# A change to a kernel

A Trainium2 kernel in Tile. Each change is traced through the code before it is run; then its result is given, and at the end why.

## The inputs

The reference program's inputs, by name, type and shape:

~~~text
x: float32 [16, 256, 320]
ctx_2048: float32 [16, 256, 512]
fside_S_0: float32 [256]
L0_xattn_Wq: float32 [320, 320]
L0_xattn_Wk: float32 [512, 320]
L0_xattn_Wv: float32 [512, 320]
L0_xattn_Wk_ip: float32 [512, 320]
L0_xattn_Wv_ip: float32 [512, 320]
L0_xattn_Wout: float32 [320, 320]
L0_xattn_bout: float32 [320]
L1_xattn_W_q: float32 [320, 320]
L1_xattn_W_k: float32 [512, 320]
L1_xattn_W_v: float32 [512, 320]
L1_xattn_W_k_ip: float32 [512, 320]
L1_xattn_W_v_ip: float32 [512, 320]
L1_xattn_W_out: float32 [320, 320]
L1_xattn_b_out: float32 [320]
~~~

## The kernel

This version passes the check below. Parts that the changes do not touch are left out, as marked.

~~~python
from contextlib import ExitStack
import concourse.bass as bass
import concourse.tile as tile
from concourse import mybir
from concourse.masks import make_identity
from concourse._compat import with_exitstack
F32 = mybir.dt.float32
FR = mybir.dt.float32r
AF = mybir.ActivationFunctionType
ALU = mybir.AluOpType
AX = mybir.AxisListType
PSUM = bass.MemoryType.PSUM
DRAM = bass.MemoryType.DRAM
B = 16
S = 256
H = 20
HP = 24
D = 16
CP = 384
E = 512
T0 = 77
NIP = 4
BI = B * NIP
T1 = S - NIP
DUP = S // 2 - NIP
SCALE = 0.25
EPS2 = 1e-24
NG = H // 4
KS0 = 127
KS1 = 50
XROW = 48
CH = H * D
SIZES = dict(RAW=2, KST=2, NP=4, NR=4, CTA=2, CTB=2, WB=4, M=2)
NS = B * NG
LEAD = 4
def RAMP(t):
    return t if t < -5 or t > 3 else (t + 5) * 0.375
PINNED = {getattr(mybir.EngineType, e) for e in ("PE",)}
BANKS = {"T": 2, "P": 1, "X": 3}
# ... lines 40 to 67 left out
):
    nc = tc.nc
    f = lambda ap: ap.bitcast(F32)
    mm = nc.tensor.matmul
    def dma(out, in_):
        return nc.sync.dma_start(*(f(ap) if ap.dtype == FR else ap for ap in (out, in_)))
    const = ctx.enter_context(tc.tile_pool(name="const", bufs=1))
    dram = ctx.enter_context(tc.tile_pool(name="dram", bufs=1, space=DRAM))
    ps = ctx.enter_context(tc.tile_pool(name="ps", bufs=2, space=PSUM))
    sb = ctx.enter_context(tc.tile_pool(name="sb", bufs=2))
    turns = []
    def bank(tag="X"):
        turn = turns.pop(0) if turns and tag == "X" else "X"
        return own(turn) if turn != "X" else ps.tile([128, 512], F32, tag=tag, name=tag, bufs=BANKS[tag])
    whole = ps.tile([128, 1024], F32, tag="S0", name="S", bufs=1)
    kept = {t: [0] + [ps.tile([128, 512], F32, tag=f"{t}{i}", name=t, bufs=1) for i in range(BANKS[t])] for t in "TP"}
    def own(tag):
        n, *ring = kept[tag]
        kept[tag][0] += 1
        return ring[n % len(ring)]
    def scores(kept=False):
        s = whole if kept else ps.tile([128, 1024], F32, tag="S", name="S", bufs=1)
        return s.rearrange("p (h t) -> p h t", h=4)
    words, slots = {"ctb": 1024, "cta": 1024, "raw": 512, "rawc": 512, "both": 2 * (S - T0), "kb": 936, "si": 256, "sp": 128, "wC": 2 * 4 * (H * D + NIP), "mt": S, "mx": 2, "tmp": (NG + 1) * 48, "kst": 4 * S, "rs": 2 * S, "P": 4 * S}, {}
    def buf(tag, shape, dtype=F32, bufs=1, name=None):
        if tag in ("wB", "wD", "vr", "raw"):
            return sb.tile(shape, dtype, tag=tag, name=name or tag, bufs=bufs)
        size = 1
        for d in shape[1:]:
            size *= d
        if tag not in slots:
            slots[tag] = [0, dtype] + [const_tile([128, max(size, words.get(tag, 0))], f"{tag}_{i}", dtype) for i in range(bufs)]
        n, kind, *ring = slots[tag]
        assert kind == dtype and len(ring) == bufs, tag
        slots[tag][0] += 1
        t = ring[n % bufs][: shape[0], :size]
        names = "abcd"[: len(shape) - 1]
        if len(names) > 1:
            t = t.rearrange(f"p ({' '.join(names)}) -> p {' '.join(names)}", **dict(zip(names, shape[1:])))
        return t
    def const_tile(shape, tag, dtype=F32):
        return const.tile(shape, dtype, tag=tag, name=tag)
    kd = [dram.tile([B // 2, 3, CH, 2, S], F32, name="kd0"), dram.tile([B, 3, CH, 1, S], F32, name="kd1")]
    vipd = dram.tile([BI, CP], F32, name="vipd")
    x1d = dram.tile([B, CP, S], F32, name="x1d")
# ... lines 113 to 115 left out
    tmask = const_tile([128, 7], "tmask")
    anchors, written = {}, [True]
    def queued(inst, *behind):
        if written[0]:
            return inst
        for other in behind or [anchors.get(inst.ins.engine)]:
            if other is not None:
                tc.add_manual_dep(
                    inst.ins, other.ins.name, mybir.DependencyInfo(mybir.DependencyClass.NoSync, mybir.DependencyReason.DATA), reason="order"
                )
        return inst
    def anchor(inst):
        anchors[inst.ins.engine] = inst
        return inst
    def halves(hi, lo, src, eng=nc.vector, loaded=False):
        order = queued if loaded else lambda inst: inst
        if len(hi.shape) != len(src.shape):
            src = src.rearrange("p (d h) -> p d h", d=D)[:, :, :H]
        order(nc.scalar.copy(hi, src))
        for i, (to, *at) in enumerate(lo if isinstance(lo, list) else [(lo,)]):
            at = (slice(None), *at)
            order((nc.gpsimd if i and loaded else eng).tensor_sub(to, src[at], f(hi)[at]))
    def rounded(w, heads=True):
        hi, last, lo = w[:, :CH], w[:, CH : CH + 64], w[:, CH + 64 :]
        if not heads:
            return hi, [(lo[:, :256], slice(0, 256)), (last, slice(256, CH))]
        view = lambda t: t.rearrange("p (d h) -> p d h", h=H)
        return view(hi), [
            (view(lo), slice(0, 13)),
            (last[:, :4], 12, slice(16, H)),
            (view(last[:, 4:]), slice(13, D)),
        ]
    def columns(s, m):
        at = m * 128 if not s else CH + 64 + m * 128
        return slice(at, at + 128)
    def rows(w, k):
        return w[k * 128 : (k + 1) * 128]
    def in_turn(parts, wait, tag="raw", eng=nc.vector, later=False):
        ahead, parts, tags = [], list(parts), tag.split()
        for i in range(len(parts) + 1):
            if len(tags) > 1:
                new = () if i else range(len(parts))
            else:
                new = range(i + 1 if i else 0, min(i + 2, len(parts)))
            if i:
                halves(*ahead.pop(0), eng, wait)
            for j in new:
                src, hi, lo = parts[j]
                raw = buf(tags[j // 2 % len(tags)], [128, 512], bufs=2)
                shape = src.shape
                raw = raw[:, : shape[1]] if len(shape) == 2 else raw.rearrange("p (k n) -> p k n", k=shape[1])
                (queued if later else lambda inst: inst)(dma(raw, src))
                ahead.append((hi, lo, raw))
            if wait:
                yield
    def weights(w_d, tag, half=None, wait=0, raw="raw"):
        n = w_d.shape[1]
        kt = w_d.shape[0] // 128
        w = buf(tag, [128, kt, 2 * CH + 4], FR)
        heads = tag != "wF"
        yield from in_turn([(rows(w_d, k)[:, : n if heads else CH], *rounded(w[:, k], heads)) for k in range(kt)], wait, raw)
        if half is not None:
            nc.vector.tensor_scalar_mul(w[:, 2, CH : 2 * CH], f(w[:, 2, CH : 2 * CH]), half)
        return lambda s, k, m: w[:, k, columns(s, m)]
    def weights_by_column(w_d, wait=0, raw="raw"):
        parts = [buf("wB", [128, 2, 4, 128], FR, bufs=SIZES["WB"]) for m in range(3)]
        src = w_d.rearrange("(k p) n -> p k n", p=128)
        yield from in_turn([(src[:, :, m * 128 : (m + 1) * 128], w[:, 0], w[:, 1]) for m, w in enumerate(parts)], wait, raw)
        return lambda s, k, m: parts[m.start // 128][:, s, k]
    def weights_by_row(w_d, wait=0, raw="raw"):
        parts = [buf("wB", [128, 2 * CH + 4], FR, bufs=SIZES["WB"]) for k in range(4)]
        yield from in_turn([(rows(w_d, k), *rounded(w)) for k, w in enumerate(parts)], wait, raw)
        return lambda s, k, m: parts[k][:, columns(s, m)]
    def prod(out, lhs, rhs, kt):
        terms = [(k, a, b) for k in range(kt) for a, b in ((0, 0), (0, 1), (1, 0))]
        first = last = None
        for i, (k, a, b) in enumerate(terms):
            last = mm(out, lhs(a, k), rhs(b, k), start=i == 0, stop=i == len(terms) - 1)
            first = first or last
        return first, last
    def prod_m(out, w, m, rhs, kt):
        if m < 2:
            prod(out, lambda s, k: w(s, k, m), rhs, kt)
            return out
        for i in range(2 * kt):
            mm(out, w(0, i // 2, 2), rhs(i % 2, i // 2), start=i == 0, stop=i == 2 * kt - 1)
        return out
    def evacuate(hi, lo, out, m):
        if m < 2:
            return halves(hi, lo, out)
        hi, lo = hi[:64], lo[:64]
        both = buf("both", list(hi.shape), bufs=2)
        nc.scalar.copy(hi, out[:64])
        nc.scalar.copy(both, out[64:])
        nc.vector.tensor_sub(out[:64], out[:64], f(hi))
        nc.vector.tensor_add(lo, out[:64], both)
    def context(b, n, wait=0):
        tiles, parts = [], []
        for k in range(0, 4, 3 - n):
            src = cT_d[:, b * S : (b + n) * S].rearrange("(k p) t -> p k t", p=128)[:, k : k + 3 - n]
            ct = buf("cta" if n == 1 or k < 2 else "ctb", [128, 2, 512], FR, bufs=SIZES["CTA" if n == 1 or k < 2 else "CTB"], name="ct")
            split = lambda t: t.rearrange("p (k t) -> p k t", t=n * S)
            parts.append((src, split(ct[:, 0]), split(ct[:, 1])))
            tiles.append(ct)
        yield from in_turn(parts, wait, "rawc raw" if b == 2 and n == 2 else "rawc", nc.gpsimd if wait and b != 2 else nc.vector, n == 2 and b > 2)
        if n == 2:
            return lambda s, k: tiles[k][:, s].rearrange("p (b t) -> p b t", b=2)
        return lambda s, k: tiles[k // 2][:, s, (k % 2) * S : (k % 2 + 1) * S]
    def split(src, neg, eng, tag):
        hl = buf(tag, [128, 5, S], FR)
        order = queued if tag == "hq" else lambda inst: inst
        order(nc.scalar.copy(hl[:, 0:3], src))
        order(eng.tensor_sub(hl[:, 3:5], src[:, 0:2], f(hl[:, 0:2])))
        order(nc.vector.scalar_tensor_tensor(hl[:, 2], f(hl[:, 2]), neg, src[:, 2], op0=ALU.mult, op1=ALU.add))
        return hl
    ct = [buf(t, [128, 2, 512], FR, bufs=2, name="ct") for t in ("cta", "cta", "ctb", "ctb")]
    ct0 = {0: lambda s, k, tiles=ct: tiles[k][:, s].rearrange("p (b t) -> p b t", b=2)}
    wkt = buf("wA", [128, 4, 2 * CH + 4], FR)
    wk0 = lambda s, k, m: wkt[:, k, columns(s, m)]
    wqt = buf("wE", [128, 3, 2 * CH + 4], FR)
    wkit = [buf("wB", [128, 2 * CH + 4], FR, bufs=SIZES["WB"]) for k in range(4)]
    wki0 = lambda s, k, m: wkit[k][:, columns(s, m)]
    x0 = buf("xq", [128, 3, S])
    wvt, wvit = buf("wC", [128, 2, 4, 320], FR), [buf("wD", [128, 2, 2, 320], FR, bufs=2) for j in range(2)]
    wv0, wvi0 = [lambda s, k: wvt[:, s, k]], [lambda s, k: wvit[k // 2][:, s, k % 2]]
    wq, wo = [lambda s, k, m: wqt[:, k, columns(s, m)]], []
# ... lines 242 to 250 left out
    qs = [const_tile([128, 4, S], f"qs{i}", FR) for i in range(SIZES["NR"])]
    ks = [const_tile([128, 4, S], f"ks{i}", FR) for i in range(SIZES["NR"])]
    V0W, V1W = 17, 22
    vr = [buf("vr", [128, 3, H * V0W + 16], bufs=3) for i in range(3)]
    vcols = lambda v, w: v[:, :, : H * w].rearrange("p t (h e) -> p t h e", e=w)
    mk = const_tile([128, 8], "mk")
    bo = const_tile([128, 2, 3], "bo")
    zone = const_tile([128, 32], "zone")
    hsn = const_tile([128, 3, 8, 2, 16], "hsn")
    def constants():
        nc.vector.memset(zone, 0.0)
        nc.vector.memset(zone[:, 21:22], 1.0)
        for i in range(SIZES["NR"]):
            nc.gpsimd.memset(f(ks[i]), 0.0)
        nc.gpsimd.memset(f(buf("q", [128, 2, 3, S], FR))[64:, :, 2], 0.0)
        for v in vr:
            nc.gpsimd.memset(v[:, :, H * V0W :], 0.0)
            nc.gpsimd.memset(vcols(v, V0W)[:, 2, :, 16], 1.0)
    def marks():
        for v in vr:
            for t in range(2):
                nc.gpsimd.tensor_copy(vcols(v, V0W)[:, t, :, 16], tmask[:, t : t + 1].to_broadcast([128, H]))
    def fields():
        ind0 = buf("nt", [128, 2, 8, 32], bufs=2, name="ind0").rearrange("p a f c -> p (a f c)")[:2, :S]
        dma(ind0, ind0_d)
        yield
        ind0r = buf("mt", [8, S], FR, name="ind0r")[:2]
        nc.scalar.copy(ind0r, ind0)
        yield
        for i in range(SIZES["NR"]):
            dma(ks[i][XROW + T0 : KS0], ind0r.unsqueeze(1).to_broadcast([2, 4, S]))
        yield
    rn = const_tile([128, BI], "rn")
    kip = const_tile([128, 2, 3, BI], "kip", FR)
    def keys_out(d, m, kst, b=slice(None)):
        rows = slice(m * 128, min(m * 128 + 128, CH))
        n = rows.stop - rows.start
        for r, s in ((slice(0, 2), 0), (slice(2, 3), 1)):
            src = kst[:n, s, b].rearrange("p b t -> p (b t)").unsqueeze(1)
            dma(d[r, rows, b].rearrange("r p b t -> p r (b t)"), src.to_broadcast([n, r.stop - r.start, src.shape[2]]))
    kts = {}
    def keys0(c):
        if c not in ct0:
# ... lines 294 to 296 left out
            get("m0t", 2 * c - 1)
            ct0[c] = yield from tiles
        ct = ct0[c]
        kt = kts[c] = buf("kb", [128, 3, 2, 2, T0 + 1], FR, name="kt")
        for m in range(3):
            kst = buf("kst", [128, 2, 2, S], FR, bufs=SIZES["KST"])
            for w, lo, hi, a, z in ((wk0, 0, T0 + 1, 0, T0), (wki0, T0 - 1, S, T0, S)):
                kp = bank()[:, : 2 * (hi - lo)].rearrange("p (b t) -> p b t", b=2)
                prod_m(kp, w, m, lambda s, k: ct(s, k)[:, :, lo:hi], 4)
                n = 64 if m == 2 else 128
                evacuate(kst[:, 0, :, a:z], kst[:, 1, :, a:z], kp[:, :, a - lo : z - lo], m)
                if a:
                    keys_out(kd[0][c], m, kst)
                else:
                    nc.gpsimd.tensor_copy(kt[:n, m, :, :, :T0], f(kst[:n, :, :, :T0]))
                yield
    def keys_first():
        ct = ct0[0]
        kst = [buf("kst", [128, 2, 2, S], FR, bufs=SIZES["KST"]) for i in range(2)]
        kst.append(buf("ho", [128, 5 * S], FR)[:, : 4 * S].rearrange("p (s b t) -> p s b t", s=2, b=2))
        kt = kts[0] = buf("kb", [128, 3, 2, 2, T0 + 1], FR, name="kt")
        nc.gpsimd.memset(f(kt), 0.0)
        out = lambda lo, hi: bank()[:, : 2 * (hi - lo)].rearrange("p (b t) -> p b t", b=2)
        kp = [out(0, T0 + 1) for m in range(3)]
        for k in range(4):
            for m in range(3):
                terms = ((0, 0), (0, 1), (1, 0))[: 3 if m < 2 else 2]
                for i, (a, c) in enumerate(terms):
                    mm(kp[m], wk0(a, k, m), ct(c, k)[:, :, : T0 + 1], start=k + i == 0, stop=k == 3 and i == len(terms) - 1)
            yield
        for m in range(3):
            n = 64 if m == 2 else 128
            evacuate(kst[m][:, 0, :, :T0], kst[m][:, 1, :, :T0], kp[m][:, :, :T0], m)
            nc.gpsimd.tensor_copy(kt[:n, m, :, :, :T0], f(kst[m][:n, :, :, :T0]))
        yield
        for m in range(3):
            kp = out(T0 - 1, S)
            prod_m(kp, wki0, m, lambda s, k: ct(s, k)[:, :, T0 - 1 : S], 4)
            evacuate(kst[m][:, 0, :, T0:], kst[m][:, 1, :, T0:], kp[:, :, 1:], m)
            keys_out(kd[0][0], m, kst[m], slice(0, 1))
            yield
        for m in range(3):
            keys_out(kd[0][0], m, kst[m], slice(1, 2))
        yield
    def values0_(b):
        ct, i = ct0[b // 2], b % 2
        V = vr[(b + 2) % 3]
        for t, (w,), lo, sc in ((0, wv0, 0, tmask[:, 0:1]), (1, wvi0, 0, tmask[:, 1:2]), (2, wvi0, 128, 1.0)):
            vp = bank()[:, :320]
            prod(vp, lambda s, k: ct(s, k)[:, i, lo : lo + 128], lambda s, k: w(s, k), 4)
            nc.scalar.activation(
                vcols(V, V0W)[:, t, :, 0:16], vp.rearrange("p (h d) -> p h d", d=D), AF.Copy, scale=sc
            )
            yield
        return V
    def tokens0(b):
        ct, i = ct0[b // 2], b % 2
        M = buf("M", [T0, 2, S], FR, bufs=SIZES["M"])
        nc.gpsimd.memset(f(M[:, :, :T0]), 0.0)
        gp = bank()
        lo = 64
        prod(gp[:T0, : S - lo], lambda s, k: ct(s, k)[:, i, :T0], lambda s, k: ct(s, k)[:, i, lo:S], 4)
        src = gp[:T0, T0 - lo : S - lo]
        nc.scalar.activation(M[:, 0, T0:], src, AF.Copy, scale=0.5)
        nc.vector.scalar_tensor_tensor(M[:, 1, T0:], src, 0.5, f(M[:, 0, T0:]), op0=ALU.mult, op1=ALU.subtract)
        yield
        return M
    w1, v1t, gmt = {}, [], []
    def weights1():
        cipn = buf("rawc", [128, 512], bufs=2, name="cipn")[:BI]
        dma(cipn, cip_d)
        hop = w1["hop"] = dram.tile([128, CP], F32, name="hop")
# ... lines 369 to 373 left out
        nc.vector.tensor_reduce(nrm, sq, axis=AX.X, op=ALU.add)
# ... lines 375 to 383 left out
        rp = bank()
# ... lines 385 to 387 left out
        raw = buf("rawc", [128, 4, BI], bufs=2, name="cipT")
# ... lines 389 to 392 left out
    def weights7():
        cip = w1["cip"]
        wki1 = yield from weights_by_row(wki1_d, 0.3, "rawc")
        for m in range(3):
            kp = prod_m(bank()[:, :BI], wki1, m, lambda s, k: cip[:, s, k], 4)
            evacuate(kip[:, 0, m], kip[:, 1, m], kp, m)
            yield
        w1["k"] = yield from weights(wk1_d, "wA", None, 0.3, "rawc")
# ... lines 401 to 403 left out
        parts = [(wv1_d[k * 128 : (k + 1) * 128], wv[:, 0, k, : H * D], wv[:, 1, k, : H * D]) for k in range(4)]
# ... lines 405 to 426 left out
    def weights2():
        wq.append((yield from weights(wq1_d, "wE", tmask[:, 3:4], 0.3, "rawc")))
    def weights4(l):
        wo.append((yield from weights((wo0_d, wo1_d)[l], "wF", tmask[:, 4:5], (0.1, 0.3)[l], "rawc")))
    def weights3():
        gm = buf("vr", [128, 3 * (H * V0W + 16)], FR, bufs=3, name="gm")
        gm = gm[:, : 7 * 128].rearrange("p (g n) -> p g n", n=128)
        nc.gpsimd.memset(f(gm), 0.0)
        gmt.append(gm)
        yield
        if len(gmt) == 2:
            one, two = [buf("rs", [128, 2 * S], bufs=2, name="one") for i in range(2)]
            w1["vb"], w1["mhalf"] = one[:, :CP], one[:, CP : CP + NG * 8]
            w1["pT"], w1["pip"] = two[:, :S], two[:, S:].rearrange("p (f c) -> p f c", c=32)
            nc.vector.memset(w1["mhalf"], -0.5)
            nc.gpsimd.memset(w1["pip"], 0.0)
    ct1, doubled = {}, {}
    def keys1(b):
        ct = ct1[b] = yield from context(b, 1, 0.3)
# ... lines 446 to 464 left out
        ct = ct1[b]
        V, G, wv = v1t[b % 2], gmt[b % 2], w1["wv"]
# ... lines 467 to 470 left out
        for t, lo, sc in ((0, 0, 1.0), (1, DUP, tm)):
# ... lines 472 to 482 left out
        for t, lo in ((0, 0), (1, DUP)):
# ... lines 484 to 509 left out
    def project(l, w, a, evac):
        terms = [(s, k, t) for k in range(2) for s, t in ((0, k), (0, 3 + k), (1, k))] + [(0, 2, 2), (1, 2, 2)]
        for m in range(3):
            pp = bank()[:, :S]
            if m < 2:
                for i, (s, k, t) in enumerate(terms):
                    mm(pp, w(s, k, m), a[:, t], start=i == 0, stop=i == len(terms) - 1)
            else:
                for t in (0, 3, 1, 4, 2):
                    mm(pp, w(0, t % 3, 2), a[:, t], start=t == 0, stop=t == 2)
            evac(m, pp)
            yield
    def queries(l, a):
        qh = buf("q", [128, 2, 3, S], FR)
        def evac(m, pp):
            evacuate(qh[:, 0, m], qh[:, 1, m], pp, m)
        qd = dram.tile([3, CH, S], F32, tag=f"qd{l}", name=f"qd{l}", bufs=2)
# ... lines 527 to 538 left out
    def stack_rows(d, g):
        return d[:, :CH].rearrange("r (d h) t -> (r d) h t", h=H)[:, 4 * g : 4 * g + 4]
    def load(src, tag, late=False):
        x = buf(tag, [128, 3, S])
        order = queued if late else lambda inst: inst
        order(dma(x, src.rearrange("(k p) t -> p k t", p=128)))
        return x
    def queries0(b):
        x = b and load(xT_d[b], "xq", b > 1 and b % 2)
        yield
        xs = split(x, tmask[:, 5:6], nc.gpsimd, "hq") if b else xs0.pop()
        yield
        return (yield from queries(0, xs))
    def semantic0(b):
        qh, qd = get("q0", b)
        NT = T0 + 1
        kt = kts[b // 2][:, :, :, b % 2]
        yield
        mh = get("m0t", b)
        tps = []
        for t in range(2):
            sf = bank()
            for k in range(3):
                qt = lambda h: qh[:, h, k, t * 128 : (t + 1) * 128]
                for h in range(2):
                    mm(sf[:, : 2 * NT].rearrange("p (s n) -> p s n", s=2), qt(h), kt[:, k], start=k + h == 0, stop=k + h == 3)
            sp = buf("sp", [128, T0], bufs=2)
            nc.scalar.copy(sp, sf[:, NT : NT + T0])
            nc.vector.tensor_add(sp, sp, sf[:, :T0])
            mz = buf("mx", [128, 2], bufs=2)
            mx, zs = mz[:, 0:1], mz[:, 1:2]
            nc.vector.tensor_reduce(mx, sp, axis=AX.X, op=ALU.max)
            nc.vector.tensor_scalar_mul(mx, mx, -SCALE)
            tps.append((sp, mx, sp, zs))
            yield
        for sp, mx, tp, zs in tps:
            nc.scalar.activation(tp, sp, AF.Exp, bias=mx, scale=SCALE, accum_out=zs)
        yield
        for sp, mx, tp, zs in tps:
            nc.vector.reciprocal(zs, zs)
            nc.scalar.activation(tp, tp, AF.Copy, scale=zs)
        yield
        tpp = bank()
        for t in range(2):
            nc.tensor.transpose(tpp[:T0, t * 128 : (t + 1) * 128], tps[t][2], ident)
        tph = buf("tph", [T0, 2, S], FR, bufs=2)
        nc.scalar.copy(tph[:, 0], tpp[:T0, :S])
        nc.vector.tensor_sub(tph[:, 1], tpp[:T0, :S], f(tph[:, 0]))
        yield
        rs = buf("rs", [128, 2, S], bufs=2)
        rp = bank().rearrange("p (t q) -> p t q", t=2)
        for t in range(2):
            mm(rp[:, t], mh[:, 0, t * 128 : (t + 1) * 128], tph[:, 1], start=True, stop=False)
            mm(rp[:, t], mh[:, 1, t * 128 : (t + 1) * 128], tph[:, 0], start=False, stop=True)
        nc.scalar.activation(rs, rp, AF.Exp, scale=SCALE)
        yield
        return qd, tph, rs, mh
    QK, P, W, R = {}, {}, {}, {}
    def stacks0(k, parts="KQTM"):
        b, g = divmod(k, NG)
        Q, K = QK[k] = qs[k % SIZES["NR"]], ks[k % SIZES["NR"]]
        for part in parts:
            if part == "K":
                anchor(dma(K[0:XROW], stack_rows(kd[0][b // 2][:, :, b % 2], g)))
            elif part == "Q":
                dma(Q[0:XROW], stack_rows(get("q0", b)[1], g))
            elif g < SIZES["NR"]:
                tph, mh = get("s0", b)[1::2] if part == "T" else (None, get("m0t", b))
                if part == "T":
                    dma(Q[XROW : XROW + T0], tph[:, 0:1].to_broadcast([T0, 4, S]))
                else:
                    dma(K[XROW : XROW + T0, :, T0:], mh[:, 0:1, T0:].to_broadcast([T0, 4, S - T0]))
    def stacks1(k):
        b, g = divmod(k - NS, NG)
        n = 2 * SIZES["NR"]
        i = ((NS - SIZES["NR"]) % SIZES["NR"]) * 2 + (k - NS) % n
        Q, K = QK[k] = [x[i // 2 % SIZES["NR"]][:, 2 * (i % 2) : 2 * (i % 2) + 2] for x in (qs, ks)]
        get("k1", b)
        qd = get("o1", b)
        for u in range(2):
            rows = slice(64 * u, 64 * u + XROW)
            hs = slice(2 * u, 2 * u + 2)
            if k - NS < n:
                dma(K[64 * u + XROW : 64 * u + KS1], w1["ind"])
            dma(K[rows], stack_rows(kd[1][b][:, :, 0], g)[:, hs])
            dma(Q[rows], stack_rows(qd, g)[:, hs])
    maxes, issues = {}, {}
    def score0(k, t):
        Q, K = QK[k]
        if t == 0:
            maxes[k] = buf("mn", [128, 2, 4, 2], FR, bufs=2)
        mn = maxes[k]
        sp = scores(True)
        for h in range(4):
            mm(sp[:, h], Q[: XROW + T0, h, t * 128 : (t + 1) * 128], K[: XROW + T0, h], start=True, stop=True)
        nc.vector.tensor_reduce(mn[:, t, :, 0], sp[:, :, :T0], axis=AX.X, op=ALU.max)
        anchor(nc.vector.tensor_reduce(mn[:, t, :, 1], sp[:, :, T0:], axis=AX.X, op=ALU.max))
    def maxima0(k, queue=nc.scalar):
        Q, mn = QK[k][0], maxes[k]
        mp = bank()
        for t in range(2):
            mm(mp[:8, t * 128 : (t + 1) * 128], mn[:, t].rearrange("p h a -> p (h a)"), ident_r, start=True, stop=True)
        mt = buf("mt", [8, S], FR)
        nc.scalar.copy(mt, mp[:8, :S])
        for h in range(4):
            issues[k] = queue.dma_start(f(Q[XROW + T0 : KS0, h]), f(mt[2 * h : 2 * h + 2]))
    def turned0(k, t):
        rs = get("s0", k // NG)[2]
        Q, K = QK[k]
# ... lines 648 to 660 left out
    def attend0(k):
        b, g = divmod(k, NG)
        v, pv = get("v0", b), own("P")
        for vt in range(3):
            values0(k, pv, v, vt)
        settle0(b, g, pv)
# ... lines 667 to 678 left out
        yield 1.0
    def values0(k, pv, v, vt):
        t, o = ((0, 0), (0, S), (1, S))[vt]
        for s in range(4):
            h = V0W * (4 * (k % NG) + s)
            mm(
                pv[32 * s : 32 * s + 32, o : o + S],
                v[:, vt, h : h + 32],
                P[k, s // 2][:, t, s % 2],
                start=vt < 2,
                stop=vt != 1,
            )
# ... lines 691 to 697 left out
        tmp = buf("tmp", [128, 2, 8, 16], bufs=2)
# ... lines 699 to 703 left out
    def gather(l, b):
        n = l * B + b - 1
        while n >= 0 and ("taken", n) not in results:
            step((f"c{n // B}", n % B))
        hT = buf("hT", [128, 3, S])
        for p in range(3):
            nc.vector.transpose(hT[:, p], hsn[:, p].rearrange("p f r d -> p (f r d)"))
        results["gathered", l, b] = hT
        return hT
    def finish(l, b, hT, resid, extra=None):
        if extra is not None:
            yield from extra(hT)
# ... lines 716 to 721 left out
        def evac(m, pp):
            n = 128 if m < 2 else 64
            nc.vector.scalar_tensor_tensor(
                y[:n, m], pp[:n], bo[:n, l, m : m + 1], resid[:n, m], op0=ALU.add, op1=ALU.add
            )
            if m == 2:
                nc.vector.tensor_add(y[:64, 2], y[:64, 2], pp[64:])
                if l == 0:
                    nc.scalar.copy(y[64:, 2], y[:64, 2])
        yield from project(l, wo[l], hh, evac)
        return y
    image = {}
    def image_scores(k, t, sp):
        b, g = divmod(k - NS, NG)
        if (g, t) == (0, 0):
            image[b] = buf("sq", [128, 2, 4, NG * NIP], bufs=2)
        sq = image[b]
        nc.vector.tensor_copy(sq[:, t, :, NIP * g : NIP * (g + 1)], sp[:, :, T1:S])
        if (g, t) == (NG - 1, 1):
            sd = dram.tile([128, 2, 4, NG * NIP], F32, tag="sd", name="sd", bufs=2)
            dma(sd, sq)
            later(0.6, lambda: image_out(b, sd))
    def image_out(b, sd):
        si = image[b] = buf("si", [128, 8, NG * NIP], bufs=3)
        for s in range(4):
            for u in range(2):
                dma(si[32 * s : 32 * s + 32, 4 * u : 4 * u + 4], sd[:, u, s].rearrange("(a r) x -> r a x", r=32))
# ... lines 749 to 755 left out
        def turned():
            for j in range(2):
                for u in range(2):
                    rows = slice(64 * u, 64 * u + KS1)
                    mm(st[u][:, j], c[1][rows, j, lo : lo + 128], c[0][rows, j], start=True, stop=True)
        def plain():
            for j in range(2):
                for u in range(2):
                    rows = slice(64 * u, 64 * u + XROW)
                    mm(sp[:, 2 * u + j], a[0][rows, j, t * 128 : (t + 1) * 128], a[1][rows, j], start=True, stop=True)
            image_scores(k + 2, t, sp)
            anchor(nc.vector.tensor_reduce(maxes[k + 2][:, t], sp[:, :, :T1], axis=AX.X, op=ALU.max))
# ... lines 768 to 778 left out
    def maxima1(k):
        Q, mn = QK[k][0], maxes[k]
        mp = bank()
        for t in range(2):
            mm(mp[:4, t * 128 : (t + 1) * 128], mn[:, t], ident_r, start=True, stop=True)
        mt = buf("mt", [8, S], FR)[:4].unsqueeze(1)
        nc.scalar.copy(mt[:, 0], mp[:4, :S])
        for u in range(2):
            nc.scalar.dma_start(
                f(Q[64 * u + XROW : 64 * u + KS1]), f(mt[2 * u : 2 * u + 2].to_broadcast([2, 2, S]))
            )
    def rounded1(k, u):
        R[k, u] = buf("ctb", [128, 2, 2, S], FR, bufs=SIZES["CTB"], name="ph")
        W[k, u] = buf("wB", [128, 2, 2, S], bufs=SIZES["WB"], name="wt")
        for t in range(2):
            nc.scalar.activation(R[k, u][:, t], P[k, u][:, t], AF.Copy, scale=0.5)
            anchor(nc.gpsimd.tensor_sub(W[k, u][:, t], P[k, u][:, t], f(R[k, u][:, t])))
    blocks = (((0, 0), (2, 1), (4, 0), (5, 1)), ((1, 0), (3, 1), (6, 1)))
    def norm1(k, u, n):
        gm = get("t1", k // NG - B)[1]
        yp = bank().rearrange("p (h t) -> p h t", h=2)
        for i, (gb, kt) in enumerate(blocks[n]):
            mm(yp, gm[:, gb], R[k, u][:, kt], start=i == 0, stop=i == len(blocks[n]) - 1)
        nc.vector.tensor_mul(W[k, u][:, n], yp, W[k, u][:, n])
    def attend1(k):
        pv = bank("P")
        ours, before = k < 2 * NS, k > NS
# ... lines 806 to 847 left out
    def settle1(k, pv):
# ... lines 849 to 866 left out
        if g == NG - 1:
            nc.gpsimd.tensor_copy(hn[:, 2, :, 1], hn[:, 2, :, 0])
            later(0.4, lambda: gather(1, b))
    def image_softmax(b, lo=0, hi=NG):
        gs, n = slice(lo, hi), hi - lo
        nt, si = norms[b][:, gs], image[b]
# ... lines 873 to 889 left out
        nc.vector.tensor_reduce(m4, a, axis=AX.X, op=ALU.max)
# ... lines 891 to 893 left out
        nc.scalar.activation(a, a, AF.Exp, scale=SCALE)
        yield
        z4 = small(1, "z4")
        nc.vector.tensor_reduce(z4, a, axis=AX.X, op=ALU.add)
# ... lines 898 to 911 left out
    def close1(b):
        hT, (pT, bd) = results["gathered", 1, b], get("i1", b)
        def extra(hT):
            for p in range(3):
                ip = bank()[:, :S]
                mm(ip, bd[:, p * 128 : (p + 1) * 128], pT, start=True, stop=True)
                nc.vector.tensor_add(hT[:, p], hT[:, p], ip)
                yield
        y = yield from finish(1, b, hT, load(x1d[b], "xc"), extra)
        dma(out_d[b].rearrange("(k p) t -> p k t", p=128), y)
    def close0(b):
        x1 = yield from finish(0, b, results["gathered", 0, b], resid0.pop() if b == 0 else load(xT_d[b], "xc"))
        dma(x1d[b].rearrange("(k p) t -> p k t", p=128), x1)
    def open1(b):
        x = load(x1d[b], "xq")
        yield
        xs = split(x, tmask[:, 5:6], nc.gpsimd, "hq")
        yield
        get("w2")
        qh, qd = yield from queries(1, xs)
        return qd
    results, tasks, clock, delayed = {}, {}, [-99.0], []
    def task(key, times, make, *needs):
        tasks[key] = [times, 0, make, needs, len(tasks)]
    def step(key):
        t = tasks[key]
        if callable(t[2]):
            for n in t[3]:
                get(*n)
            t[2] = t[2]()
        try:
            next(t[2])
            t[1] += 1
        except StopIteration as e:
            results[key] = e.value
            del tasks[key]
    def get(*key):
        while key not in results:
            step(key)
        return results[key]
    def when(key):
        times, i, _, _, n = tasks[key]
        return times[min(i, len(times) - 1)], n
    def later(slots, make):
        delayed.append((clock[0] + slots, make))
    def fill(now):
        clock[0] = now
        for x in sorted(delayed, key=lambda x: x[0]):
            if x[0] <= now:
                delayed.remove(x)
                x[1]()
        while tasks:
            key = min(tasks, key=when)
            if when(key)[0] > now:
                break
            step(key)
    def shifted(n, *times):
        return [RAMP(n + t) for t in times]
    resid0 = []
    FIRST = {"k0": [-1, 0.2, 0.6, 0.6, 1, 1.2, 1.6, 1.6, 2, 2.2, 2.6], "s0": [-1, -1, -1, -1, -1, 0.2, 0.6]}
    for c in range(B // 2):
        n, k = 10 * c, [("k0", c)] if c else []
        task(("k0", c), FIRST["k0"] if c == 1 else shifted(n, -14.4, -13.3, -13, -12.4, -12, -11.4, -10.8, -9.8, -9.4, -9, -8.4), (lambda c=c: keys0(c)) if c else keys_first,
             *([("w4", 0)] if c > 1 else []))
        task(("q0", 2 * c), shifted(n, -11.8, -11, -10, -9, -8), lambda b=2 * c: queries0(b))
        task(("q0", 2 * c + 1), shifted(n, -5.4, -4, -3, -2.8, -2), lambda b=2 * c + 1: queries0(b))
        task(("m0t", 2 * c), shifted(n, -7.4), lambda b=2 * c: tokens0(b), *k)
        task(("m0t", 2 * c + 1), shifted(n, -4.8), lambda b=2 * c + 1: tokens0(b), *k)
        task(("v0", 2 * c), shifted(n, -7, -5.4, -5), lambda b=2 * c: values0_(b), *k)
        task(("v0", 2 * c + 1), shifted(n, -4, -3.8, -3.4), lambda b=2 * c + 1: values0_(b), *k)
        for b, t in ((2 * c, (-7.4, -6.4, -6, -5.4, -5, -4.4, -3.4)), (2 * c + 1, (-2.4, -1.8, -1.4, -1, -0.8, 0, 1.2))):
            task(("s0", b), FIRST["s0"] if b == 1 else shifted(n, *t), lambda b=b: semantic0(b), ("q0", b), ("m0t", b))
            task(("c0", b), shifted(5 * b, *((6, 7.6, 8, 8.2) if b % 2 == 0 else (6, 7.2, 8.2, 9.2) if b < B - 1 else (7, 7.67, 8, 8.67))), lambda b=b: close0(b), ("gathered", 0, b), ("w4", 0))
    for b in range(B):
        n = NS + 5 * b
        task(("k1", b), shifted(n, -7, -6.67, -6.33, -5.67, -5, -4.67), lambda b=b: keys1(b), ("w2",), *([("grams", b - 1)] if b else []), *([("w4", 1)] if b > 2 else []))
        task(("t1", b), shifted(n, -3.67, -3, -2.67, -2.33, -1.67), lambda b=b: tokens1(b), ("k1", b), ("w3", b % 2))
        task(("o1", b), shifted(n, -8.33, -7.67, -6.67, -5.33, -4.33, -4), lambda b=b: open1(b), ("w7",), ("c0", b), *([("o1", b - 1)] if b else []))
# ... lines 990 to 1002 left out
    def stacks(k):
        if 0 <= k < 2 * NS:
            (stacks0 if k < NS else stacks1)(k)
    def ahead(k, t):
        if k < NS:
            score0(k, t)
        else:
            both1(k - 2, t)
    def maxima(k):
        if k < 2 * NS:
            (maxima0 if k < NS else maxima1)(k)
    xs0 = []
    def begin():
        parts = lambda *keys: [step(key) for key in keys if key in tasks]
        k0, q0, s0, m0, v0 = [(t, 0) for t in ("k0", "q0", "s0", "m0t", "v0")]
        k1, q1, s1, m1, v1 = [(t, 1) for t in ("k0", "q0", "s0", "m0t", "v0")]
        landed = {}
        places = [buf("rs", [128, 2, S], bufs=2).rearrange("p t q -> p (t q)") for i in range(2)]
        xc = buf("xc", [128, 3, S]).rearrange("p k t -> p (k t)")
        places += [xc[:, :320], xc[:, 320:]]
        def land(*names):
            for n in names:
                src, hi, lo, tag = first[n]
                raw = places.pop(0) if tag is None else buf(tag, [128, 512], bufs=SIZES["NP"] if tag == "P" else 2)
                raw = landed[n] = raw[:, : src.shape[1]]
                dma(raw, src)
        def high(*names):
            for n in names:
                nc.scalar.copy(first[n][1], view(n))
        def low(*names, eng=nc.vector):
            for n in names:
                lo = first[n][2]
                for to, *at in lo if isinstance(lo, list) else [(lo,)]:
                    at = (slice(None), *at)
                    eng.tensor_sub(to, view(n)[at], f(first[n][1])[at])
        def view(n):
            src, hi = landed[n], first[n][1]
            return src if len(hi.shape) == len(src.shape) else src.rearrange("p (d h) -> p d h", d=D)[:, :, :H]
# ... lines 1041 to 1149 left out
_ORDER = [
# ... lines 1151 to 1155 left out
def _layout(np, inputs):
    a = {k: np.asarray(v) for k, v in inputs.items()}
    x, c = a["x"], a["ctx_2048"]
    def cols_dh(w):
        w = w.reshape(w.shape[0], H, D).transpose(0, 2, 1)
        return np.pad(w, ((0, 0), (0, 0), (0, HP - H))).reshape(w.shape[0], CP)
    def twice(w, axis):
        return np.concatenate([w, np.take(w, range(256, 320), axis)], axis)
    def by_slot(w):
        w = w.reshape(NG, 4, D, -1)
        w = np.concatenate([w, w[-1:]])
        return w.reshape(3, 2, 4, D, -1).transpose(0, 2, 1, 3, 4).reshape(CP, -1)
    def bias(v):
        return twice(v, 0).reshape(3, 128).T
    p = np.arange(128)
    t = np.arange(S)
    o = {
# ... lines 1173 to 1176 left out
        "mk": np.tile(a["fside_S_0"].reshape(8, 32).T, (4, 1)),
# ... lines 1178 to 1200 left out
def kernel(**inputs):
# ... lines 1202 to 1206 left out
    for name, a in zip(_ORDER, _layout(_np, inputs)):
        arrays[f"in_{name}_dram"] = a
        args.append(nc.dram_tensor(f"in_{name}_dram", a.shape, F32, kind="ExternalInput").ap())
    args.append(nc.dram_tensor("out_0_dram", (B, CP, S), F32, kind="ExternalOutput").ap())
# ... lines 1211 to 1216 left out
~~~

## The check

Each version is built for the chip and then run in the instruction-level simulator with its race detector on. The run must end, and the outputs must be finite and agree with the reference within bounds. A version can fail by a data race, a semaphore race, a deadlock, NaN or inf, wrong values, a read of memory that it has not written, or a refusal by the build. The simulator fills memory that was never written with NaN and refuses most reads of bytes that still belong to an earlier tile. Tile gives a tile its slot at its first write; tiles of one tag take their slots in the order in which the code first writes them, while other ready work may be reordered; a deadlock over slots is found when the kernel is built. The race detector takes semaphore waits and drains, with what follows from them, as order. Queue order serves between TensorE's matmuls and transposes, except in the row-tile case below; on another engine it does not order a compute instruction's write after an earlier compute instruction's read, whatever the distance. It also counts as data races, when nothing orders them, two engines on one PSUM bank and 32-partition quadrant, reads included; two matmuls from different row tiles of one tiling mode into one bank and quadrant; and two Pool instructions in which different Q7 cores both read or both write the same 16 partitions, the cores being counted from each operand's start partition. A wait on an engine's compute instruction covers its earlier compute instructions. Most reads of SBUF or PSUM bytes last written under another tensor's name are refused, padding included.

## Change 1, to the kernel above

~~~diff
--- before.py
+++ after.py
@@ -22,6 +22,10 @@
 NIP = 4
 BI = B * NIP
 T1 = S - NIP
+LI = S - T0
+IB, TA = 205, 384
+TB, TE = TA + T0, TA + 2 * T0
+CW = TB + 128
 DUP = S // 2 - NIP
 SCALE = 0.25
 EPS2 = 1e-24
@@ -88,7 +92,7 @@
     def scores(kept=False):
         s = whole if kept else ps.tile([128, 1024], F32, tag="S", name="S", bufs=1)
         return s.rearrange("p (h t) -> p h t", h=4)
-    words, slots = {"ctb": 1024, "cta": 1024, "raw": 512, "rawc": 512, "both": 2 * (S - T0), "kb": 936, "si": 256, "sp": 128, "wC": 2 * 4 * (H * D + NIP), "mt": S, "mx": 2, "tmp": (NG + 1) * 48, "kst": 4 * S, "rs": 2 * S, "P": 4 * S}, {}
+    words, slots = {"ctb": 2 * CW, "cta": 2 * CW, "raw": TE, "rawc": TE, "both": 2 * (S - T0), "kb": 936, "si": 256, "sp": 128, "wC": 2 * 4 * (H * D + NIP), "mt": S, "mx": 2, "tmp": (NG + 1) * 48, "kst": 4 * S, "rs": 2 * S, "P": 4 * S}, {}
     def buf(tag, shape, dtype=F32, bufs=1, name=None):
         if tag in ("wB", "wD", "vr", "raw"):
             return sb.tile(shape, dtype, tag=tag, name=name or tag, bufs=bufs)
@@ -161,10 +165,15 @@
                 halves(*ahead.pop(0), eng, wait)
             for j in new:
                 src, hi, lo = parts[j]
-                raw = buf(tags[j // 2 % len(tags)], [128, 512], bufs=2)
-                shape = src.shape
-                raw = raw[:, : shape[1]] if len(shape) == 2 else raw.rearrange("p (k n) -> p k n", k=shape[1])
-                (queued if later else lambda inst: inst)(dma(raw, src))
+                raw = buf(tags[j // 2 % len(tags)], [128, TE], bufs=2)
+                pieces = src if isinstance(src, list) else [(lambda raw: raw, src)]
+                if isinstance(src, list):
+                    raw = raw[:, :TE]
+                else:
+                    shape = src.shape
+                    raw = raw[:, : shape[1]] if len(shape) == 2 else raw[:, : shape[1] * shape[2]].rearrange("p (k n) -> p k n", k=shape[1])
+                for to, piece in pieces:
+                    (queued if later else lambda inst: inst)(dma(to(raw), piece))
                 ahead.append((hi, lo, raw))
             if wait:
                 yield
@@ -209,17 +218,30 @@
         nc.scalar.copy(both, out[64:])
         nc.vector.tensor_sub(out[:64], out[:64], f(hi))
         nc.vector.tensor_add(lo, out[:64], both)
+    def pair(a, start, stride, n):
+        (row, rows), (step, _) = a.ap
+        return type(a)(a.tensor, a.offset + start * step, [[row, rows], [stride * step, 2], [step, n]])
+    def turned_round(b):
+        return b > 1 and b % 2 == 0
+    def text_image(b):
+        return (slice(LI, S), slice(0, LI)) if turned_round(b) else (slice(0, T0), slice(T0, S))
     def context(b, n, wait=0):
         tiles, parts = [], []
         for k in range(0, 4, 3 - n):
-            src = cT_d[:, b * S : (b + n) * S].rearrange("(k p) t -> p k t", p=128)[:, k : k + 3 - n]
-            ct = buf("cta" if n == 1 or k < 2 else "ctb", [128, 2, 512], FR, bufs=SIZES["CTA" if n == 1 or k < 2 else "CTB"], name="ct")
-            split = lambda t: t.rearrange("p (k t) -> p k t", t=n * S)
-            parts.append((src, split(ct[:, 0]), split(ct[:, 1])))
+            ct = buf("cta" if n == 1 or k < 2 else "ctb", [128, 2, 512 if n == 1 else CW], FR, bufs=SIZES["CTA" if n == 1 or k < 2 else "CTB"], name="ct")
+            if n == 2:
+                row = cT_d[k * 128 : (k + 1) * 128, b * S : (b + 2) * S].rearrange("p (b t) -> p b t", b=2)
+                to = lambda raw: (pair(raw, 0, IB, LI), raw[:, TA:TE].rearrange("p (b t) -> p b t", b=2))
+                src = [(lambda raw: to(raw)[0], row[:, :, T0:]), (lambda raw: to(raw)[1], row[:, :, :T0])]
+                parts.append((src, ct[:, 0, :TE], ct[:, 1, :TE]))
+            else:
+                src = cT_d[:, b * S : (b + n) * S].rearrange("(k p) t -> p k t", p=128)[:, k : k + 2]
+                split = lambda t: t.rearrange("p (k t) -> p k t", t=S)
+                parts.append((src, split(ct[:, 0]), split(ct[:, 1])))
             tiles.append(ct)
         yield from in_turn(parts, wait, "rawc raw" if b == 2 and n == 2 else "rawc", nc.gpsimd if wait and b != 2 else nc.vector, n == 2 and b > 2)
         if n == 2:
-            return lambda s, k: tiles[k][:, s].rearrange("p (b t) -> p b t", b=2)
+            return lambda s, k: tiles[k][:, s]
         return lambda s, k: tiles[k // 2][:, s, (k % 2) * S : (k % 2 + 1) * S]
     def split(src, neg, eng, tag):
         hl = buf(tag, [128, 5, S], FR)
@@ -228,8 +250,10 @@
         order(eng.tensor_sub(hl[:, 3:5], src[:, 0:2], f(hl[:, 0:2])))
         order(nc.vector.scalar_tensor_tensor(hl[:, 2], f(hl[:, 2]), neg, src[:, 2], op0=ALU.mult, op1=ALU.add))
         return hl
-    ct = [buf(t, [128, 2, 512], FR, bufs=2, name="ct") for t in ("cta", "cta", "ctb", "ctb")]
-    ct0 = {0: lambda s, k, tiles=ct: tiles[k][:, s].rearrange("p (b t) -> p b t", b=2)}
+    ct = [buf(t, [128, 2 * CW], FR, bufs=2, name="ct") for t in ("cta", "cta", "ctb", "ctb")]
+    slack = [t[:, 4 * S :] for t in ct]
+    ct = [t[:, : 4 * S].rearrange("p (s t) -> p s t", s=2) for t in ct]
+    ct0 = {0: lambda s, k, tiles=ct: tiles[k][:, s]}
     wkt = buf("wA", [128, 4, 2 * CH + 4], FR)
     wk0 = lambda s, k, m: wkt[:, k, columns(s, m)]
     wqt = buf("wE", [128, 3, 2 * CH + 4], FR)
@@ -257,11 +281,15 @@
     bo = const_tile([128, 2, 3], "bo")
     zone = const_tile([128, 32], "zone")
     hsn = const_tile([128, 3, 8, 2, 16], "hsn")
+    smask = const_tile([128, 2], "smask")
     def constants():
         nc.vector.memset(zone, 0.0)
         nc.vector.memset(zone[:, 21:22], 1.0)
-        for i in range(SIZES["NR"]):
-            nc.gpsimd.memset(f(ks[i]), 0.0)
+        for t in slack:
+            nc.gpsimd.memset(f(t), 0.0)
+        for i in range(2):
+            nc.gpsimd.memset(smask[:, i : i + 1], float(i))
+            nc.gpsimd.memset(smask[: 128 - T0, i : i + 1], float(1 - i))
         nc.gpsimd.memset(f(buf("q", [128, 2, 3, S], FR))[64:, :, 2], 0.0)
         for v in vr:
             nc.gpsimd.memset(v[:, :, H * V0W :], 0.0)
@@ -270,6 +298,7 @@
         for v in vr:
             for t in range(2):
                 nc.gpsimd.tensor_copy(vcols(v, V0W)[:, t, :, 16], tmask[:, t : t + 1].to_broadcast([128, H]))
+    fused = []
     def fields():
         ind0 = buf("nt", [128, 2, 8, 32], bufs=2, name="ind0").rearrange("p a f c -> p (a f c)")[:2, :S]
         dma(ind0, ind0_d)
@@ -277,8 +306,9 @@
         ind0r = buf("mt", [8, S], FR, name="ind0r")[:2]
         nc.scalar.copy(ind0r, ind0)
         yield
-        for i in range(SIZES["NR"]):
-            dma(ks[i][XROW + T0 : KS0], ind0r.unsqueeze(1).to_broadcast([2, 4, S]))
+        for i in range(2):
+            fused.append(buf("M", [T0 + 2, 2, S], FR, bufs=SIZES["M"]))
+            dma(fused[i][T0:, 0], ind0r)
         yield
     rn = const_tile([128, BI], "rn")
     kip = const_tile([128, 2, 3, BI], "kip", FR)
@@ -300,18 +330,21 @@
         kt = kts[c] = buf("kb", [128, 3, 2, 2, T0 + 1], FR, name="kt")
         for m in range(3):
             kst = buf("kst", [128, 2, 2, S], FR, bufs=SIZES["KST"])
-            for w, lo, hi, a, z in ((wk0, 0, T0 + 1, 0, T0), (wki0, T0 - 1, S, T0, S)):
-                kp = bank()[:, : 2 * (hi - lo)].rearrange("p (b t) -> p b t", b=2)
-                prod_m(kp, w, m, lambda s, k: ct(s, k)[:, :, lo:hi], 4)
-                n = 64 if m == 2 else 128
-                evacuate(kst[:, 0, :, a:z], kst[:, 1, :, a:z], kp[:, :, a - lo : z - lo], m)
-                if a:
-                    keys_out(kd[0][c], m, kst)
-                else:
-                    nc.gpsimd.tensor_copy(kt[:n, m, :, :, :T0], f(kst[:n, :, :, :T0]))
-                yield
+            flat = lambda s: kst[:, s].rearrange("p b t -> p (b t)")
+            n = 64 if m == 2 else 128
+            kp = prod_m(bank()[:, : 2 * T0], wk0, m, lambda s, k: ct(s, k)[:, TA:TE], 4)
+            text = slice(LI, LI + 2 * T0)
+            evacuate(flat(0)[:, text], flat(1)[:, text], kp, m)
+            for i in range(2):
+                nc.gpsimd.tensor_copy(kt[:n, m, i, :, :T0], f(flat(i)[:n, text]).rearrange("p (b t) -> p b t", b=2))
+            yield
+            kp = bank()[:, : 2 * LI + 2]
+            prod_m(kp.rearrange("p (b t) -> p b t", b=2), wki0, m, lambda s, k: pair(ct(s, k), 0, IB - 1, LI + 1), 4)
+            evacuate(pair(flat(0), 0, S + T0, LI), pair(flat(1), 0, S + T0, LI), pair(kp, 0, LI + 2, LI), m)
+            keys_out(kd[0][c], m, kst)
+            yield
     def keys_first():
-        ct = ct0[0]
+        ct = lambda s, k: ct0[0](s, k).rearrange("p (b t) -> p b t", b=2)
         kst = [buf("kst", [128, 2, 2, S], FR, bufs=SIZES["KST"]) for i in range(2)]
         kst.append(buf("ho", [128, 5 * S], FR)[:, : 4 * S].rearrange("p (s b t) -> p s b t", s=2, b=2))
         kt = kts[0] = buf("kb", [128, 3, 2, 2, T0 + 1], FR, name="kt")
@@ -341,24 +374,54 @@
     def values0_(b):
         ct, i = ct0[b // 2], b % 2
         V = vr[(b + 2) % 3]
-        for t, (w,), lo, sc in ((0, wv0, 0, tmask[:, 0:1]), (1, wvi0, 0, tmask[:, 1:2]), (2, wvi0, 128, 1.0)):
+        def product(w, at, *to):
             vp = bank()[:, :320]
-            prod(vp, lambda s, k: ct(s, k)[:, i, lo : lo + 128], lambda s, k: w(s, k), 4)
-            nc.scalar.activation(
-                vcols(V, V0W)[:, t, :, 0:16], vp.rearrange("p (h d) -> p h d", d=D), AF.Copy, scale=sc
+            prod(vp, lambda s, k: ct(s, k)[:, at : at + 128], lambda s, k: w[0](s, k), 4)
+            for v, t, sc in to:
+                nc.scalar.activation(
+                    vcols(v, V0W)[:, t, :, 0:16], vp.rearrange("p (h d) -> p h d", d=D), AF.Copy, scale=sc
+                )
+        def mark(t, sc):
+            if b > 1:
+                nc.gpsimd.tensor_copy(vcols(V, V0W)[:, t, :, 16], sc.to_broadcast([128, H]))
+        if turned_round(b):
+            masks = smask[:, 1:2], smask[:, 0:1]
+        else:
+            masks = tmask[:, 0:1], tmask[:, 1:2]
+        mixed, whole = (i * S, i * S + 128) if b < 2 else ((TA - 128 + T0, 0), (TB, S))[i]
+        mark(0, masks[0])
+        product(wv0, mixed, (V, 0, masks[0]))
+        yield
+        if b < 2:
+            product(wvi0, mixed, (V, 1, masks[1]))
+            yield
+        mark(1, masks[1])
+        product(wvi0, whole, (V, 2, 1.0))
+        yield
+        if turned_round(b):
+            product(
+                wvi0,
+                128,
+                (V, 1, masks[1]),
+                (vr[(b + 3) % 3], 1, tmask[:, 1:2]),
             )
             yield
         return V
     def tokens0(b):
         ct, i = ct0[b // 2], b % 2
-        M = buf("M", [T0, 2, S], FR, bufs=SIZES["M"])
-        nc.gpsimd.memset(f(M[:, :, :T0]), 0.0)
+        text, image = text_image(b)
+        M = buf("M", [T0 + 2, 2, S], FR, bufs=SIZES["M"])
+        if b == 2:
+            for to, at in ((text, slice(0, T0)), (image, slice(T0, S))):
+                dma(M[T0:, 0, to], fused[1][T0:, 0, at])
+        nc.gpsimd.memset(f(M[:T0, :, text]), 0.0)
         gp = bank()
-        lo = 64
-        prod(gp[:T0, : S - lo], lambda s, k: ct(s, k)[:, i, :T0], lambda s, k: ct(s, k)[:, i, lo:S], 4)
-        src = gp[:T0, T0 - lo : S - lo]
-        nc.scalar.activation(M[:, 0, T0:], src, AF.Copy, scale=0.5)
-        nc.vector.scalar_tensor_tensor(M[:, 1, T0:], src, 0.5, f(M[:, 0, T0:]), op0=ALU.mult, op1=ALU.subtract)
+        rows, lo = (i * S, i * S + 64) if b < 2 else ((TA, 0), (TB, S - 64))[i]
+        prod(gp[:T0, : S - 64], lambda s, k: ct(s, k)[:, rows : rows + T0], lambda s, k: ct(s, k)[:, lo : lo + S - 64], 4)
+        at = 0 if turned_round(b) else T0 - 64
+        src = gp[:T0, at : at + LI]
+        nc.scalar.activation(M[:T0, 0, image], src, AF.Copy, scale=0.5)
+        nc.vector.scalar_tensor_tensor(M[:T0, 1, image], src, 0.5, f(M[:T0, 0, image]), op0=ALU.mult, op1=ALU.subtract)
         yield
         return M
     w1, v1t, gmt = {}, [], []
@@ -588,8 +651,8 @@
         rs = buf("rs", [128, 2, S], bufs=2)
         rp = bank().rearrange("p (t q) -> p t q", t=2)
         for t in range(2):
-            mm(rp[:, t], mh[:, 0, t * 128 : (t + 1) * 128], tph[:, 1], start=True, stop=False)
-            mm(rp[:, t], mh[:, 1, t * 128 : (t + 1) * 128], tph[:, 0], start=False, stop=True)
+            mm(rp[:, t], mh[:T0, 0, t * 128 : (t + 1) * 128], tph[:, 1], start=True, stop=False)
+            mm(rp[:, t], mh[:T0, 1, t * 128 : (t + 1) * 128], tph[:, 0], start=False, stop=True)
         nc.scalar.activation(rs, rp, AF.Exp, scale=SCALE)
         yield
         return qd, tph, rs, mh
@@ -607,7 +670,7 @@
                 if part == "T":
                     dma(Q[XROW : XROW + T0], tph[:, 0:1].to_broadcast([T0, 4, S]))
                 else:
-                    dma(K[XROW : XROW + T0, :, T0:], mh[:, 0:1, T0:].to_broadcast([T0, 4, S - T0]))
+                    dma(K[XROW : XROW + T0 + 2], mh[:, 0:1].to_broadcast([T0 + 2, 4, S]))
     def stacks1(k):
         b, g = divmod(k - NS, NG)
         n = 2 * SIZES["NR"]
@@ -631,8 +694,9 @@
         sp = scores(True)
         for h in range(4):
             mm(sp[:, h], Q[: XROW + T0, h, t * 128 : (t + 1) * 128], K[: XROW + T0, h], start=True, stop=True)
-        nc.vector.tensor_reduce(mn[:, t, :, 0], sp[:, :, :T0], axis=AX.X, op=ALU.max)
-        anchor(nc.vector.tensor_reduce(mn[:, t, :, 1], sp[:, :, T0:], axis=AX.X, op=ALU.max))
+        text, image = text_image(k // NG)
+        nc.vector.tensor_reduce(mn[:, t, :, 0], sp[:, :, text], axis=AX.X, op=ALU.max)
+        anchor(nc.vector.tensor_reduce(mn[:, t, :, 1], sp[:, :, image], axis=AX.X, op=ALU.max))
     def maxima0(k, queue=nc.scalar):
         Q, mn = QK[k][0], maxes[k]
         mp = bank()
@@ -679,6 +743,8 @@
         yield 1.0
     def values0(k, pv, v, vt):
         t, o = ((0, 0), (0, S), (1, S))[vt]
+        if turned_round(k // NG):
+            t = 1 - t
         for s in range(4):
             h = V0W * (4 * (k % NG) + s)
             mm(
@@ -977,8 +1043,8 @@
         task(("q0", 2 * c + 1), shifted(n, -5.4, -4, -3, -2.8, -2), lambda b=2 * c + 1: queries0(b))
         task(("m0t", 2 * c), shifted(n, -7.4), lambda b=2 * c: tokens0(b), *k)
         task(("m0t", 2 * c + 1), shifted(n, -4.8), lambda b=2 * c + 1: tokens0(b), *k)
-        task(("v0", 2 * c), shifted(n, -7, -5.4, -5), lambda b=2 * c: values0_(b), *k)
-        task(("v0", 2 * c + 1), shifted(n, -4, -3.8, -3.4), lambda b=2 * c + 1: values0_(b), *k)
+        task(("v0", 2 * c), shifted(n, -7, -5.4, -4.4), lambda b=2 * c: values0_(b), *k)
+        task(("v0", 2 * c + 1), shifted(n, -4, -3.4), lambda b=2 * c + 1: values0_(b), *k)
         for b, t in ((2 * c, (-7.4, -6.4, -6, -5.4, -5, -4.4, -3.4)), (2 * c + 1, (-2.4, -1.8, -1.4, -1, -0.8, 0, 1.2))):
             task(("s0", b), FIRST["s0"] if b == 1 else shifted(n, *t), lambda b=b: semantic0(b), ("q0", b), ("m0t", b))
             task(("c0", b), shifted(5 * b, *((6, 7.6, 8, 8.2) if b % 2 == 0 else (6, 7.2, 8.2, 9.2) if b < B - 1 else (7, 7.67, 8, 8.67))), lambda b=b: close0(b), ("gathered", 0, b), ("w4", 0))
@@ -1023,7 +1089,7 @@
         def land(*names):
             for n in names:
                 src, hi, lo, tag = first[n]
-                raw = places.pop(0) if tag is None else buf(tag, [128, 512], bufs=SIZES["NP"] if tag == "P" else 2)
+                raw = places.pop(0) if tag is None else buf(tag, [128, 512 if tag == "P" else TE], bufs=SIZES["NP"] if tag == "P" else 2)
                 raw = landed[n] = raw[:, : src.shape[1]]
                 dma(raw, src)
         def high(*names):
~~~

### Trace

1. The hunks, in order.
- Constants: LI=179, IB=205, TA=384, TB=461, TE=538, CW=589.
- `words`: cta and ctb rows go to 1178 words, raw and rawc to 538.
- `in_turn`: `raw` is `[128, TE]`; a list source gives several DMAs into one raw.
- New helpers `pair`, `turned_round`, `text_image`.
- `context`, n=2: two DMAs per part, hi and lo are `ct[:, s, :TE]`.
- First `ct` tiles: 1024 words plus `slack`.
- `constants`: `ks` memset removed; `slack` and `smask` memsets added on Pool.
- `fields`: indicator rows go to the "M" ring, partitions 77 and 78.
- `keys0`: new column ranges in `ct`, `kst`, X banks, and the copy into `kt` split in two; `keys_first`: the rearrange moved into its own `ct`.
- `values0_`: shared product, masks, a write into `vr[(b + 3) % 3]`.
- `tokens0`: M has 79 partitions; one DMA pair at b=2.
- `semantic0`, `stacks0`, `score0`, `values0`: slices and turned order.
- Task times for "v0"; `land` shape.

2. What do the two DMAs of `context` write? `pair(raw, 0, IB, LI)` has steps [205, 2], [1, 179], so columns 0..178 and 205..383. `raw[:, TA:TE]` is 384..537. Both match the source shapes [128, 2, 179] and [128, 2, 77]. The lambdas bind `to` late, but every `to` computes the same thing, and `row` is evaluated per trip. Columns 179..204, 26 words per partition, get no DMA.

3. What reads raw? For a list source `raw = raw[:, :TE]`, and `halves` runs `nc.scalar.copy(hi, src)` and `tensor_sub(to, src[at], ...)` with `at = (slice(None),)`. Both read all 538 columns, the 26-word gap included. The writer of the gap depends on the tag.

4. Tag "rawc". It is not in `("wB", "wD", "vr", "raw")`, so it is a ring of two const tiles, `rawc_0` and `rawc_1`. An earlier load at least 205 columns wide under the same name leaves finite bytes there. Whether `land` has done so for both is in `begin`, which is left out. If it has not, the copy reads memory never written.

5. Tag "raw". `context` passes `"rawc raw" if b == 2 and n == 2`. The call sits in the left-out lines of `keys0`, but this printed condition names the case, and task ("k0", 1) runs `keys0(1)` with 1 not in `ct0`. With n=2 there are 4 parts, and `tags[j // 2 % 2]` gives rawc for j=0 and 1, raw for j=2 and 3. For "raw", `buf` returns `sb.tile(shape, dtype, tag=tag, ...)`, a fresh tile each call. Before the change the single DMA filled all 512 columns that were read. Now the fresh tile is written only at 0..178, 205..383 and 384..537. No memset or other write touches 179..204 under that tile. The ScalarE copy for j=2 therefore reads bytes that belong to an earlier "raw" tile or were never written. The check refuses such a read, padding included, and no schedule avoids it.

6. `ct` padding. With shape [128, 2, 589], s=0 is words 0..588 and s=1 is 589..1177. `product(wv0, TB)` reads columns 461..588, so words 538..588 and 1127..1177 lie beyond TE. The first were written by the first pair's 1024 words, the second by `nc.gpsimd.memset(f(t), 0.0)` on `slack` (1024..1177). Both are under the same const tile, so this read is covered.

7. `keys0`. The text product has 154 columns and lands in flat 179..332: A text, then B text. The image product reads 0..179 and 204..383, 2×180=360 columns, within one bank. `pair(kp, 0, 181, 179)` picks 0..178 and 181..359, dropping the two gap columns. The destinations are 0..178 and 333..511. All 512 words of `kst[:, s]` are written before `keys_out`. Batch A is image then text and batch B is text then image, which `text_image` matches. `both` needs 358 words and has 358. Column 77 of `kt` keeps the zero from `keys_first` in the single "kb" buffer.

8. `values0_`, b=2. `mixed`=333 reads 333..460; rows 51..127 are A text, and `smask[:, 1]` is 0 below 51 and 1 above. `whole`=0 gives image tokens 0..127, key block 0, which `t = 1 - t` selects. The product at 128 has rows 0..50 as A image (`smask[:, 0]`), rows 51..76 from the gap, and rows 77..127 as columns 205..255, B's tokens 77..127, under `tmask[:, 1:2]`. For b=3, S=256 gives 256..383, B's tokens 128..255. The indices agree. The gap rows are masked by multiplying with 0, which would not remove a NaN. The `smask` memsets all start at partition 0, so the same Q7 cores serve the same partitions, and Tile tracks the overwrite.

9. Is `vr[(b + 3) % 3]` free? For b=2 it is `vr[2]`, the V of batch 0 and later of batch 3. The write is traced at RAMP(5.6)=5.6, and batch 0's groups are k=0..4. Whether `attend0(4)` is traced by then is set in `slot0`, left out. At worst this gives wrong values, seen only at the end of a run.

10. `tokens0`. For i=0 the moving columns are 0..191 and `at`=0 takes 0..178. For i=1 they are 192..383 and `at`=13 starts at 205. Gap columns land only in unread PSUM columns. If `fields` takes slots 0 and 1 first, batch b uses slot b%2; at b=2 slot 0 gets the turned indicator from `fused[1]`, and even batches keep it. The call order is in `begin`, left out.

11. Removed `ks` memset. Rows 0..47 come from the "K" DMA and rows 48..126 from the widened "M" DMA over all 256 columns. It runs for g=0..3, which covers all four ring entries; g=4 reuses the entry of g=0. The source `mh[:, 0:1]` is fully written by the memset, the activation and the indicator DMA. `stacks1` writes its own rows 64u..64u+49. Nothing printed reads row 127.

12. Space. Growth per partition is 4×154×4=2464 bytes for cta and ctb, 4×26×4=416 for raw and rawc, and a little for `smask`: about 3 KiB. The total cannot be formed from the printed lines, so a refusal for space stays possible but unproven. PSUM use is unchanged.

13. Weighing. A build refusal would come first but rests on no printed line. The read in step 5 is certain on every schedule: at the latest the third part of `context(2, 2)` copies columns 179..204 of a fresh "raw" tile that nothing wrote. It comes early in layer 0, ahead of any NaN from step 8 or wrong values from step 9. The rawc case of step 4, if it strikes earlier, is of the same kind. The run is expected to stop on a read of unwritten or foreign bytes.

Verdict before the run: it reads memory that it has not written, or goes out of bounds (chance of passing: 7 in 100).

### Result

The version read memory that it had not written, or went out of bounds.

~~~text
RuntimeError: Attempt to read data for sbuf tensor raw_621 (id: 76) accessed memory that's potentially conflicting with
  - raw_232 (line 98, id: 61)
~~~

## Trying a fix

Step 5 found this: `raw_621` (id 76) is a fresh "raw" tile of `context(2, 2)`, with columns 179 to 204 unwritten; `raw_232` (id 61, line 98) is the conflicting tile. The gap needs finite data in every part, rawc included, so `context` loads it.

~~~diff
--- before.py
+++ after.py
@@ -233,5 +233,5 @@
                 row = cT_d[k * 128 : (k + 1) * 128, b * S : (b + 2) * S].rearrange("p (b t) -> p b t", b=2)
                 to = lambda raw: (pair(raw, 0, IB, LI), raw[:, TA:TE].rearrange("p (b t) -> p b t", b=2))
-                src = [(lambda raw: to(raw)[0], row[:, :, T0:]), (lambda raw: to(raw)[1], row[:, :, :T0])]
+                src = [(lambda raw: to(raw)[0], row[:, :, T0:]), (lambda raw: raw[:, LI:IB], row[:, 1, : IB - LI]), (lambda raw: to(raw)[1], row[:, :, :T0])]
                 parts.append((src, ct[:, 0, :TE], ct[:, 1, :TE]))
             else:
~~~

The three loads now cover 179, 26, 179 and 154 columns, all 538 that `halves` reads, with finite context values; the masks and unread PSUM columns discard the gap. No space is added, only one more DMA per part, with waits set by Tile. The remaining risk is a hidden fault: the early write to `vr[(b + 3) % 3]`, which rests on the left-out `slot0`, or the "M" ring order. A pass is somewhat more likely than not. Chance of passing: 66 in 100.

The patched version passed the check.

The run confirms that the refused read is gone and no further fault stopped the check; the patched version was not run on a chip. It cures the fault and keeps the change, for one more load per part. That the gap "needs finite data in every part, rawc included" is a guess: the left-out lines of `begin` may already fill both "rawc" tiles.

## Why change 1 failed

A tile from `sb.tile` owns only what is written under its own name: the check's rule refuses most reads of bytes last written under another, padding included, and this ScalarE copy is such a read. Before, source and destination were both 512 columns wide. "rawc" escapes this refusal because its const tiles keep their names.

By the code, likely only the checker objects: the printed "raw" tiles are loaded from fp32 inputs, so the stale words are likely finite, and the gap's products are dropped or masked, with `tmask` not printed.

The trace in hindsight. Step 5 decided it, and it holds.

The patched version loads the gap in every two-batch part. So the "rawc" doubt of step 4, and the NaN doubt of step 8 as far as it comes from the staged gap, are closed there. The `vr[(b + 3) % 3]` doubt of step 9 stands unchanged in the code and did not fail in the simulator. Step 12's space doubt is settled, since the build succeeded.

Steps 4, 9 and 10 rested on left-out lines of `begin` and `slot0`. Step 5 inferred the call in `keys0` from the printed condition. Step 8 assumed the values of `tmask`.

To carry over. When one full DMA into a staging tile becomes several strided pieces, list the columns written against the columns the next instruction reads. For each tag that can supply the tile, check whether it is a fresh pool tile, where a gap that the next instruction reads needs its own write, unless the read is cut to skip it. A kept tile needs an earlier write under its own name there.
